# A change to a kernel

A Trainium2 kernel in raw Bass. Each change is traced through the code before it is run; then its result is given, and at the end why.

## The inputs

From the reference program:

~~~python
kernel_name = 'mk_gnn_preln_d4_gnn_r16_283d7e'
~~~

The reference program's inputs, by name, type and shape:

~~~text
x: float32 [3125, 128]
src: int32 [103125]
dst: int32 [103125]
edge_type_8: int32 [103125]
edge_weight: float32 [103125]
node_type_8: int32 [3125]
L0_gnn_W1: float32 [128, 128]
L0_gnn_b1: float32 [128]
L0_gnn_W2: float32 [128, 128]
L0_gnn_b2: float32 [128]
L1_gnn_Wq: float32 [128, 128]
L1_gnn_bq: float32 [128]
L1_gnn_Wk: float32 [128, 128]
L1_gnn_bk: float32 [128]
L1_gnn_Wv: float32 [128, 128]
L1_gnn_bv: float32 [128]
L1_gnn_Ws: float32 [128, 128]
L1_gnn_bs: float32 [128]
L1_gnn_Wg: float32 [384, 1]
L1_gnn_bg: float32 [1]
L1_gnn_gamma: float32 [128]
L1_gnn_beta: float32 [128]
L1_gnn_alpha: float32 []
L2_gnn_Wl1: float32 [128, 128]
L2_gnn_bl1: float32 [128]
L2_gnn_Wr1: float32 [128, 128]
L2_gnn_br1: float32 [128]
L2_gnn_att1: float32 [4, 32]
L2_gnn_b1: float32 [128]
L2_gnn_Wl2: float32 [128, 128]
L2_gnn_bl2: float32 [128]
L2_gnn_Wr2: float32 [128, 128]
L2_gnn_br2: float32 [128]
L2_gnn_att2: float32 [1, 128]
L2_gnn_b2: float32 [128]
L3_gnn_Wk: float32 [2, 8, 128, 128]
L3_gnn_Wq: float32 [2, 8, 128, 128]
L3_gnn_Wv: float32 [2, 8, 128, 128]
L3_gnn_Wa: float32 [2, 8, 128, 128]
L3_gnn_pri: float32 [2, 8, 8]
L3_gnn_Watt: float32 [2, 8, 8, 16, 16]
L3_gnn_Wmsg: float32 [2, 8, 8, 16, 16]
L3_gnn_skip: float32 [2, 8]
L3_gnn_ln_g: float32 [2, 128]
L3_gnn_ln_b: float32 [2, 128]
L3_gnn_Wff: float32 [128, 128]
L3_gnn_bff: float32 [128]
~~~

## The kernel

This version passes the check below. Parts that the changes do not touch are left out, as marked.

~~~python
from contextlib import ExitStack
import numpy as np
import concourse.bass as bass
from concourse import mybir
F32 = mybir.dt.float32
I32 = mybir.dt.int32
BF16 = mybir.dt.bfloat16
ALU = mybir.AluOpType
ACT = mybir.ActivationFunctionType
AX = mybir.AxisListType.X
P = 128
N = 3125
# ... lines 13 to 20 left out
J = 4
GT = GC * J
NT_MAX = (E + NB * (P - 1)) // P
NG = (NT_MAX + GT - 1) // GT
# ... lines 25 to 41 left out
UNITS = GT // 2
ACC_STEPS = 1 + GT
# ... lines 44 to 57 left out
    def wait(self, eng, pass_no, n):
        if isinstance(n, int) and pass_no * self.per_pass + n <= 0:
            return
        eng.wait_ge(self.sem, n + pass_no * self.per_pass)
# ... lines 62 to 75 left out
def build(nc, A, out):
    st = ExitStack()
    with st:
# ... lines 79 to 137 left out
        ps = st.enter_context(nc.psum_tensor("ps", [P, 8, 512], F32))
# ... lines 139 to 145 left out
        rows_here = [[Signal(sem(f"rows_here_{u}{j}"), 64 * ((NG + 1 - u) // 2)) for j in range(J)] for u in range(2)]
        rows3_here = [[Signal(sem(f"rows3_here_{w}{j}"), 64 * ((NG + 2 - w) // 3)) for j in range(J)] for w in range(3)]
        rows4_here = [[Signal(sem(f"rows4_here_{w}{j}"), 64 * ((NG + 3 - w) // 4)) for j in range(J)] for w in range(4)]
        gate = sem("gate")
        NCH = NG * J
# ... lines 151 to 184 left out
        excol_ready = Signal(sem("exp_columns_ready"), NG)
        exv_ready = Signal(sem("weighted_rows_ready"), NCH)
        p_ready = Signal(sem("partial_ready"), UNITS * NG)
        acc_step = Signal(sem("acc_step"), ACC_STEPS * NG)
        env = Shared()
        env.acc, env.acc_step, env.added, env.ends_back, env.back_ready, env.blkK = acc, acc_step, added, ends_back, back_ready, blkK
# ... lines 191 to 195 left out
        env.ewE, env.exT, env.ex_ready, env.excol_ready, env.exv, env.exv_ready = ewE, exT, ex_ready, excol_ready, exv, exv_ready
# ... lines 197 to 204 left out
        env.oht_made, env.oht_ready, env.onesF, env.p0_ready, env.p_ready = oht_made, oht_ready, onesF, p0_ready, p_ready
        env.prod, env.prod_ready = prod, prod_ready
        env.ps, env.r_at, env.relE, env.rflat, env.rows, env.rows_here = ps, r_at, relE, rflat, rows, rows_here
# ... lines 208 to 233 left out
    rflat, oh, small, ps = e.rflat, e.oh, e.small, e.ps
# ... lines 235 to 327 left out
    sem, ps, onesF = e.sem, e.ps, e.onesF
# ... lines 329 to 405 left out
    rflat, oh, small, ps, w = e.rflat, e.oh, e.small, e.ps, e.wts
# ... lines 407 to 416 left out
    R = small[:, 32:64]
# ... lines 418 to 563 left out
def static(s, below):
    return isinstance(s, int) and s < below
def gather_rows(nc, e, block, pass_no, table, home, free, free_before, here, buffers, ways):
    @block.gpsimd
    def _(pool):
        def group(s, w, q):
            v = w % buffers
            e.idx_ready.wait(pool, pass_no, s + 1)
            for t in range(GT):
                if t % GC == 0 and not static(s, buffers):
                    free.wait(pool, pass_no - free_before, J * (s - buffers) + t // GC + 1)
# ... lines 575 to 582 left out
def weighted_pass(nc, e):
    V, ps = nc.vector, e.ps
# ... lines 585 to 587 left out
    with nc.Block() as block:
# ... lines 589 to 595 left out
        def _(sp):
            def slot(s, u, q):
                sp.wait_ge(e.oh_ready, J * (s + 1))
                sp.dma_start(e.oh_d[bass.ds(s * P, P), :], e.oh[:, u, :, :].rearrange("p t n -> p (t n)")).then_inc(e.oh_kept[u], 16)
                sp.wait_ge(e.oht_ready, J * (s + 1))
# ... lines 601 to 607 left out
        def _(act):
            def slot(s, u, q):
                stored(act, u, q)
                for j in range(J):
                    act.wait_ge(e.oht_made, J * s + j + 1)
                    nc.scalar.activation(e.ohT[:, u, j * GC * P:(j + 1) * GC * P], ps[:, BT + j % 2, :], ACT.Copy).then_inc(e.oht_ready, 1)
                    e.rows_here[u][j].wait(act, 0, 64 * (q + 1))
                    if not static(s, 2):
                        e.p0_ready.wait(act, 0, J * (s - 2) + j + 1)
# ... lines 617 to 624 left out
        def _(dve):
            def onehots(s, u, q):
                stored(dve, u, q)
                if not static(s, 2):
                    e.p0_ready.wait(dve, 0, J * (s - 1))
                for j in range(J):
# ... lines 631 to 633 left out
            def add(s, u):
                for j in range(J):
                    bs = sum_places(nc, e, s * GT + GC * j, GC)
                    e.p0_ready.wait(dve, 0, J * s + j + 1)
# ... lines 638 to 654 left out
        def _(pe):
            def turn(s, u, j):
                pe.wait_ge(e.oh_ready, J * s + j + 1)
                if not (static(s, 1) and j < 2):
                    pe.wait_ge(e.oht_ready, J * s + j - 1)
# ... lines 660 to 662 left out
            def slot(s, u, q):
                turn(s, u, 0)
                for j in range(J):
                    if j + 1 < J:
                        turn(s, u, j + 1)
                    e.rows_weighed.wait(pe, 0, J * s + j + 1)
                    if j >= 2:
                        e.added.wait(pe, 0, GT * s + GC * (j - 1))
                    elif not static(s, 2):
# ... lines 672 to 679 left out
def attention_pass(nc, e, no, H, table, width, index, scale, gat):
    V, ps = nc.vector, e.ps
    a_no = no - 1
# ... lines 683 to 709 left out
    def home(v, j):
        if not gat and v == 2:
            return spare[j].rearrange("p (t d) -> p t d", d=width)
        at = (v * J + j) * GC * width
# ... lines 714 to 718 left out
    with nc.Block() as block:
# ... lines 720 to 724 left out
        def _(sp):
            def turned_onehots(s, u):
                if not static(s, 2):
                    e.z_ready.wait(sp, a_no, J * (s - 1))
                    e.column_kept.wait(sp, a_no, s - 1)
                sp.dma_start(e.ohT[:, u, :], e.oht_d[bass.ds(s * P, P), :]).then_inc(e.oht_here[u].sem, 16)
            def onehots(s, u):
                if not static(s, 2):
                    e.p_ready.wait(sp, a_no, UNITS * (s - 1))
                sp.dma_start(e.oh[:, u, :, :].rearrange("p t n -> p (t n)"), e.oh_d[bass.ds(s * P, P), :]).then_inc(e.oh_here[u].sem, 16)
            def flags(s, u):
                if not static(s, 2):
# ... lines 737 to 752 left out
        def _(act):
# ... lines 754 to 756 left out
            def keep_scores(s):
                e.turned_ready.wait(act, a_no, s + 1)
                if not static(s, 1):
# ... lines 760 to 767 left out
            def exp_columns(s):
                e.back_ready.wait(act, a_no, s + 1)
                nc.scalar.activation(exvH[:, :, :, hs], exE, ACT.Copy).then_inc(e.excol_ready.sem, 1)
            def slot(s, w, qw, cur=True, chain=True, weigh=True, ahead=True):
                u, q = two(w, qw)
                if weigh:
# ... lines 774 to 781 left out
            for s in range(ways):
                slot(s, s, 0, chain=s > 0, weigh=s > 1)
            turns(slot, ways, NG - 1, ways)
            slot(NG - 1, (NG - 1) % ways, (NG - 1) // ways, ahead=False)
            slot(NG, NG % ways, NG // ways, cur=False)
            slot(NG + 1, (NG + 1) % ways, (NG + 1) // ways, cur=False, chain=False)
        @block.vector
        def _(dve):
            def product(s, w, qw, j):
                c, k = J * s + j, j % 2
                v, qv = buffer(w, qw)
                e.z_ready.wait(dve, a_no, c + 1)
                here[v][j].wait(dve, here_no, 64 * (qv + 1))
                if not (static(s, 1) and j < 2):
                    e.score_ready.wait(dve, a_no, c - 1)
                V.tensor_tensor(e.prod[:, k, :].rearrange("p (g d) -> p g d", d=D), home(v, j)[:, :, 0:D],
                                ps[:, BZ + k, :].rearrange("p (g d) -> p g d", d=D), ALU.add if gat else ALU.mult).then_inc(e.prod_ready.sem, 1)
            def leaky(s, j):
                if gat:
                    e.prod_ready.wait(dve, a_no, J * s + j + 1)
                    pr = e.prod[:, j % 2, :]
                    V.scalar_tensor_tensor(pr, pr, 0.2, pr, ALU.mult, ALU.max).then_inc(e.leaky_step.sem, 1)
            def weight_att(s, j):
                if gat:
                    e.leaky_step.wait(dve, gat_no, J * s + j + 1)
                    pr = e.prod[:, j % 2, :].rearrange("p (g d) -> p g d", d=D)
                    V.tensor_tensor(pr, pr, att.unsqueeze(1).to_broadcast([P, GC, D]), ALU.mult).then_inc(e.att_step.sem, 1)
            def score(s, j):
                if gat:
                    e.att_step.wait(dve, gat_no, J * s + j + 1)
                else:
                    e.prod_ready.wait(dve, a_no, J * s + j + 1)
                V.tensor_reduce(scE[:, GC * j:GC * (j + 1), :], e.prod[:, j % 2, :].rearrange("p (g h d) -> p g h d", g=GC, h=H),
                                AX, ALU.add).then_inc(e.score_ready.sem, 1)
            def scan_tiles(s, u, q):
                e.sc_kept.wait(dve, a_no, s + 1)
                flags_in(dve, u, q)
                V.tensor_tensor_scan(forward[:, P - 1::-1], e.segF[0:L, u, 0:P], e.scS[0:L, :], -BIG, ALU.add, ALU.max).then_inc(e.scan_step.sem, 1)
                V.tensor_tensor_scan(backward[:, P - 1::-1], e.segF[0:L, u, P:0:-1], e.scS[0:L, P - 1::-1], -BIG, ALU.add, ALU.max)\
                    .then_inc(e.scan_step.sem, 1)
            def turn_ends(s):
                e.scan_step.wait(dve, a_no, 2 * s + 2)
                V.transpose(by_end[0], e.ends[0:LP, :, 0:QUAD]).then_inc(e.ends_turned.sem, 1)
            def chain_forward(s, u):
                e.ends_turned.wait(dve, a_no, s + 1)
                e.carry_kept.wait(dve, a_no, s + 1)
                V.tensor_tensor_scan(chain_flat[1], e.linkF[0:LP, u, 0:2 * RUNS], chain_flat[0], -BIG, ALU.add, ALU.max)\
                    .then_inc(e.chain_step.sem, 1)
            def chain_backward(s, u):
                e.chain_step.wait(dve, a_no, s + 1)
                V.tensor_tensor_scan(chain_flat[2][:, 2 * RUNS - 1::-1], e.linkF[0:LP, u, 2 * RUNS:0:-1], chain_flat[1][:, 2 * RUNS - 1::-1],
                                     -BIG, ALU.add, ALU.max).then_inc(e.chain_ready.sem, 1)
            def hand_back_ends(s):
                e.chain_ready.wait(dve, a_no, s + 1)
                V.tensor_tensor(e.fall[0:LP, :], e.chainG[0:LP, :, 0], e.chainY[0:LP, :, 0], ALU.subtract).then_inc(e.fall_ready.sem, 1)
                V.tensor_copy(e.chainX[0:LP, :, 0], e.chainY[0:LP, :, 2 * GT]).then_inc(e.carry_kept.sem, 1)
                V.transpose(endMax, by_end[1]).then_inc(e.ends_back.sem, 1)
            def open_drop(s):
                e.fall_ready.wait(dve, a_no, s + 1)
                V.tensor_tensor(e.drop[0:LP, :, :], e.fall[0:LP, :].unsqueeze(1).to_broadcast([LP, P // QUAD, 2]),
                                bc(e.ident[0:LP, 0:P:QUAD], 2), ALU.mult).then_inc(e.drop_ready.sem, 1)
            def max_forward(s, u):
                e.ends_back.wait(dve, a_no, s + 1)
                V.tensor_tensor_scan(e.segM[0:L, 0, :], e.segF[0:L, u, 0:P], e.scS[0:L, :], e.endMax[0:L, 0, 0:1], ALU.add, ALU.max)\
                    .then_inc(e.max_step.sem, 1)
            def max_backward(s, u):
                e.max_step.wait(dve, a_no, 2 * s + 1)
                if gat and not static(s, 1):
                    e.back_ready.wait(dve, a_no, s)
                V.tensor_tensor_scan(e.segM[0:L, 1, P - 1::-1], e.segF[0:L, u, P:0:-1], e.segM[0:L, 0, P - 1::-1], e.endMax[0:L, 1, 0:1],
                                     ALU.add, ALU.max).then_inc(e.max_step.sem, 1)
            def less_maximum(s):
                e.max_step.wait(dve, a_no, 2 * s + 2)
                V.tensor_tensor(e.shiftS[0:L, :], e.scS[0:L, :], e.segM[0:L, 1, :], ALU.subtract).then_inc(e.shifted.sem, 1)
            def rescale(s, u, b):
                e.scale_ready.wait(dve, a_no, s + 1)
                e.acc_step.wait(dve, a_no, ACC_STEPS * s)
                a = e.acc[:, bass.ds(b, HW)].rearrange("p (h c) -> p h c", h=H)
                V.tensor_tensor(a, a, bc(e.dropE[:, u, 0:H], W), ALU.mult).then_inc(e.acc_step.sem, 1)
            def last_maxima(s):
                if gat:
                    V.tensor_tensor(exvT[:, :, HW:PW], mxE, bc(e.lastE[:, bass.ds(s * GT, GT)], H), ALU.mult)
            def weigh(s, v, j):
                V.tensor_tensor(exvH[:, GC * j:GC * (j + 1), :, 0:hs],
# ... lines 866 to 872 stand in the diff
                at = 256 * (t % 2)
                V.tensor_tensor(a, a, ps[:, BP + (t // 2) % 4, at:at + PW], ALU.add).then_inc(e.acc_step.sem, 1)
            def blocks_of(s, first):
                return sum_places(nc, e, GT * s + first, 8)
            def slot(s, w, qw, cur=True, chain=True, weighs=True, late=True, index_on=True):
                r, p, o = s - 1, s - 2, s - 3
                v, rq = two(*place(w, qw, ways, -1))
                vp = (w - 2) % buffers
                if index_on:
                    keep_index(nc, e, index, s + buffers - 2, vp)
                def late_adds(n, m):
                    if late:
                        for k in range(n, m):
# ... lines 886 to 891 stand in the diff
                late_adds(3, 5)
                if chain:
                    turn_ends(r)
                late_adds(5, 8)
# ... lines 896 to 905 stand in the diff
                    product(s, w, qw, 0)
                if chain:
                    chain_backward(r, v)
                if cur:
                    leaky(s, 0)
                if chain:
                    hand_back_ends(r)
                if cur:
                    weight_att(s, 0)
                if chain:
                    open_drop(r)
                if cur:
                    score(s, 0)
                if weighs:
                    for t in range(3):
                        add(p, t, bp[t])
                if cur:
                    product(s, w, qw, 1)
                if weighs:
                    add(p, 3, bp[3])
                if cur:
                    leaky(s, 1)
                if cur:
                    weight_att(s, 1)
                    score(s, 1)
                if chain:
                    max_forward(r, v)
                    max_backward(r, v)
                    less_maximum(r)
                if weighs:
                    add(p, 4, bp[4])
                if cur:
                    product(s, w, qw, 2)
                if weighs:
                    add(p, 5, bp[5])
                if cur:
                    leaky(s, 2)
                    weight_att(s, 2)
                if weighs:
                    add(p, 6, bp[6])
                if cur:
                    score(s, 2)
                if weighs:
                    add(p, 7, bp[7])
                if cur:
                    product(s, w, qw, 3)
                    leaky(s, 3)
                    weight_att(s, 3)
                    score(s, 3)
            V.memset(e.chainX[0:LP, :, 0:1], -BIG).then_inc(e.carry_kept.sem, 1)
            for s in range(buffers):
                keep_index(nc, e, index, s, s)
            for s in range(ways):
                slot(s, s, 0, chain=s > 0, weighs=s > 1, late=s > 2, index_on=s > 1)
            turns(slot, ways, NG - buffers + 2, ways)
            for s in range(NG - buffers + 2, NG):
                slot(s, s % ways, s // ways, index_on=False)
            for n in range(3):
                slot(NG + n, (NG + n) % ways, (NG + n) // ways, cur=False, chain=n < 1, weighs=n < 2, index_on=False)
        @block.tensor
        def _(pe):
            def dst_rows(s, w, qw, j, bs):
                u, q = two(w, qw)
                c, k = J * s + j, j % 2
                if not (static(s, 1) and j < 2):
                    e.prod_ready.wait(pe, a_no, c - 1)
                for g in range(GC):
                    t = GC * j + g
                    ins = nc.tensor.matmul(ps[:, BZ + k, g * P:(g + 1) * P], e.ohT[:, u, t * P:(t + 1) * P],
                                           kRows[:, bass.ds(bs[t % 8], D)], start=True, stop=True)
                ins.then_inc(e.z_ready.sem, 1)
            def turn_scores(s):
                e.score_ready.wait(pe, a_no, J * (s + 1))
                nc.tensor.transpose(scoresP, e.sc[:, 0:L], e.ident[:, :]).then_inc(e.turned_ready.sem, 1)
            def spread_drop(s):
                e.drop_ready.wait(pe, a_no, s + 1)
                nc.tensor.matmul(dropP, e.onesF[0:LP, :], e.drop[0:LP, :, :].rearrange("p q h -> p (q h)")[:, 0:H], start=True, stop=True)\
                    .then_inc(e.drop_in.sem, 1)
            def turn_back(s):
                e.ex_ready.wait(pe, a_no, s + 1)
                ins = nc.tensor.transpose(ps[:, BE, 0:L], e.exT[0:L, :], e.ident[0:L, 0:L])
                if gat:
                    ins = nc.tensor.transpose(ps[:, BE, 128:128 + L], e.segM[0:L, 1, :], e.ident[0:L, 0:L])
                ins.then_inc(e.back_ready.sem, 1)
            def sums(s, u, q, n):
                if n == 0:
# ... lines 992 to 998 stand in the diff
                    ins = nc.tensor.matmul(ps[:, BP + n % 4, 256 * g:256 * g + PW], e.oh[:, u, t, :], exvT[:, t, :], start=True, stop=True)
                ins.then_inc(e.p_ready.sem, 1)
            def blocks_of(s, first):
                return row_places(nc, e, kRows, GT * s + first, 8)
            def slot(s, w, qw, cur=True, chain=True, weighs=True, ahead=True):
                r, p = s - 1, s - 2
                u, pq = two(*place(w, qw, ways, -2))
                wn, qn = place(w, qw, ways, 1)
                if weighs:
                    e.oh_here[u].wait(pe, a_no, 16 * (pq + 1))
                if cur:
                    bs = blocks_of(s, 8)
                if weighs:
                    for n in range(4):
                        sums(p, u, pq, n)
                if chain:
                    spread_drop(r)
                if cur:
                    dst_rows(s, w, qw, 2, bs)
                if weighs:
                    sums(p, u, pq, 4)
                    sums(p, u, pq, 5)
                if cur:
                    dst_rows(s, w, qw, 3, bs)
                if weighs:
                    sums(p, u, pq, 6)
                    sums(p, u, pq, 7)
                if chain:
                    turn_back(r)
                if cur and ahead:
                    un, un_q = two(wn, qn)
                    e.oht_here[un].wait(pe, a_no, 16 * (un_q + 1))
                    bn = blocks_of(s + 1, 0)
                    dst_rows(s + 1, wn, qn, 0, bn)
                if cur:
                    turn_scores(s)
                if cur and ahead:
                    dst_rows(s + 1, wn, qn, 1, bn)
            e.oht_here[0].wait(pe, a_no, 16)
            b0 = blocks_of(0, 0)
            for j in range(2):
                dst_rows(0, 0, 0, j, b0)
            for s in range(ways):
                slot(s, s, 0, chain=s > 0, weighs=s > 1)
            turns(slot, ways, NG - 1, ways)
            slot(NG - 1, (NG - 1) % ways, (NG - 1) // ways, ahead=False)
            slot(NG, NG % ways, NG // ways, cur=False)
            slot(NG + 1, (NG + 1) % ways, (NG + 1) // ways, cur=False, chain=False)
class Stage:
    def __init__(self, e, name):
        self.e, self.name, self.sems = e, name, {}
    def __getitem__(self, what):
        if what not in self.sems:
            self.sems[what] = self.e.nc.alloc_semaphore(name=f"{self.name}_{what}")
        return self.sems[what]
    def __enter__(self):
        return self
    def __exit__(self, *_):
        self.e.nc.clear_and_free_semaphores(list(self.sems.values()))
        self.e.nc.all_engine_barrier()
def load_row(nc, eng, dst, src, done):
    n = dst.shape[1]
    eng.dma_start(dst, src.rearrange("(a n) -> a n", a=1).to_broadcast([P, n])).then_inc(done, 16)
def over(ap, n=NB):
    return ap.unsqueeze(1).to_broadcast([P, n, ap.shape[1]])
def project(nc, e, block, S, tag, parts, nout):
    turned, copied, done, taken, ready = (S[f"{tag}_{w}"] for w in ("turned", "copied", "done", "taken", "ready"))
    np_ = len(parts)
    at_hand = S[f"{tag}_at_hand"]
    @block.gpsimd
    def _(pool):
        pool.wait_ge(ready, 1)
        def body(b, k, first):
            if not first:
                pool.wait_ge(turned, b - 1)
            for n, (nodes, _) in enumerate(parts):
                ins = nc.gpsimd.tensor_copy(e.prod[:, k, n * P:(n + 1) * P], nodes[:, bass.ds(b, 1), :].rearrange("p b d -> p (b d)"))
            ins.then_inc(at_hand, 1)
        over_blocks(pool, body)
    @block.tensor
# ... lines 1079 to 1170 left out
    S = Stage(e, "n0")
# ... lines 1172 to 1187 left out
    S = Stage(e, "n1")
# ... lines 1189 to 1245 left out
def gat_projections(nc, A, e, block, S, layer, H):
# ... lines 1247 to 1260 left out
    def on_dve(dve, c):
        dve.wait_ge(S["w"], 16 * 5)
        V.memset(e.small[:, 0:1], 0.0).then_inc(S["p_ready"], 1)
# ... lines 1264 to 1278 left out
    S = Stage(e, "n2")
# ... lines 1280 to 1329 left out
    S = Stage(e, "n3")
# ... lines 1331 to 1378 left out
        self.nc, self.e, self.S, self.tag, self.col, self.block_of, self.made = nc, e, S, tag, col, block_of, made
# ... lines 1380 to 1431 left out
def l3_stage(nc, A, e, name, done, to_come, out):
    S = Stage(e, name)
# ... lines 1434 to 1444 left out
    with S, nc.Block() as block:
# ... lines 1446 to 1637 left out
        def _(dve):
# ... lines 1639 to 1656 left out
            def from_gat(i, k):
# ... lines 1658 to 1666 left out
                elif k == 1:
# ... lines 1668 to 1671 left out
                elif k == 2:
# ... lines 1673 to 1679 left out
            def from_layer(i, k):
# ... lines 1681 to 1688 left out
                elif k == 1:
# ... lines 1690 to 1699 left out
                elif k == 2:
# ... lines 1701 to 1793 left out
~~~

## The check

Each version is built for the chip and then run in the instruction-level simulator with its race detector on. The run must end, and the outputs must be finite and agree with the reference within bounds. A version can fail by a data race, a semaphore race, a deadlock, NaN or inf, wrong values, a read of memory that it has not written, or a refusal by the build. The simulator fills memory that was never written with NaN and refuses most reads of bytes that still belong to an earlier tile. The race detector takes semaphore waits and drains, with what follows from them, as order. Queue order serves between TensorE's matmuls and transposes, except in the row-tile case below; on another engine it does not order a compute instruction's write after an earlier compute instruction's read, whatever the distance. It also counts as data races, when nothing orders them, two engines on one PSUM bank and 32-partition quadrant, reads included; two matmuls from different row tiles of one tiling mode into one bank and quadrant; and two Pool instructions in which different Q7 cores both read or both write the same 16 partitions, the cores being counted from each operand's start partition. A wait on an engine's compute instruction covers its earlier compute instructions. Most reads of SBUF or PSUM bytes last written under another tensor's name are refused, padding included.

## Change 1, to the kernel above

~~~diff
--- before.py
+++ after.py
@@ -866,7 +866,7 @@
                                 home(v, j)[:, :, vrow:vrow + D].rearrange("p g (h d) -> p g h d", h=H),
                                 bc(exE[:, GC * j:GC * (j + 1), :], hs), ALU.mult).then_inc(e.exv_ready.sem, 1)
             def add(s, t, b):
-                if t % 2 == 0:
+                if t % 2 == 0 and t < 8:
                     e.p_ready.wait(dve, a_no, UNITS * s + t // 2 + 1)
                 e.acc_step.wait(dve, a_no, ACC_STEPS * s + 1 + t)
                 a = e.acc[:, bass.ds(b, PW)]
@@ -886,6 +886,13 @@
                             add(o, 8 + k, bb[k])
                 if late:
                     bb = blocks_of(o, 8)
+                if weighs:
+                    e.excol_ready.wait(dve, a_no, p + 1)
+                    if late:
+                        e.p_ready.wait(dve, a_no, UNITS * (o + 1))
+                    last_maxima(p)
+                    for j in range(J):
+                        weigh(p, vp, j)
                 late_adds(0, 3)
                 if chain:
                     scan_tiles(r, v, rq)
@@ -896,10 +903,6 @@
                 if weighs:
                     bp = blocks_of(p, 0)
                     rescale(p, w % 2, bp[0])
-                    e.excol_ready.wait(dve, a_no, p + 1)
-                    last_maxima(p)
-                    for j in range(J):
-                        weigh(p, vp, j)
                 if chain:
                     chain_forward(r, v)
                 if cur:
@@ -992,7 +995,9 @@
                     e.exv_ready.wait(pe, a_no, J * s + 1)
                 elif n == 2:
                     e.exv_ready.wait(pe, a_no, J * (s + 1))
-                elif n == 4 or n == 6:
+                if n in (0, 2) and not static(s, 1):
+                    e.acc_step.wait(pe, a_no, ACC_STEPS * (s - 1) + 1 + 2 * (n + 6))
+                if n == 4 or n == 6:
                     e.acc_step.wait(pe, a_no, ACC_STEPS * s + 1 + 2 * (n - 2))
                 for g in range(2):
                     t = 2 * n + g
~~~

### Trace

1. The hunks, in order.
 - `add`: the `p_ready` wait now happens only for even t below 8.
 - DVE `slot`: `excol_ready` wait, `last_maxima(p)` and four `weigh(p, vp, j)` move ahead of `late_adds(0, 3)`, with a new wait `p_ready >= UNITS*(o+1)` when `late`. Touches `exvT`, `exv_ready`, PSUM `exE`/`mxE`.
 - The same block leaves its old place after `rescale`.
 - PE `sums`: the `elif` becomes `if`; for n 0 and 2 with s≥1 a new wait on `acc_step`. Touches banks `BP + n % 4`.

2. Constants: GT=16 (J=4, `UNITS = GT // 2`=8 products of two tiles, implied by `for n in range(4)` up to `sums(p,u,pq,7)` and adds up to 8+k), so ACC_STEPS=17 and GC=4. Unit n writes bank BP+n%4, halves at 0 and 256; `add(t)` reads bank (t//2)%4, so t=0,1 and 8,9 share bank BP.

3. Does the removed wait for t≥8 leave late adds unordered after their matmuls? Late adds in slot s are group o=s-3, t=8..15, needing `p_ready` up to 8o+8. The new wait `p_ready >= UNITS * (o + 1)` under `late` covers all. It sits inside `if weighs`. Tail: n=0 (slot NG): weighs, late. n=1 (slot NG+1): weighs n<2, late. n=2 (slot NG+2): `weighs=n < 2` is False, `late` stays True, so o=NG-1 and `late_adds` run with no `p_ready` wait.

4. Is slot NG+2's gap closed otherwise? DVE's last earlier `p_ready` wait is in slot NG+1: `add(p, 6)` with p=NG-1, `UNITS*(NG-1)+4`. Then `add(p,7)`. Adds 8..15 of group NG-1 wait only for `acc_step >= 17*(NG-1)+1+t`, which the DVE's own adds raise. Units 4..7 of NG-1 come from PE `sums(p, u, pq, 4..7)` in PE slot NG+1. Unit 4 waits `acc_step >= 17s+1+4`, i.e. adds 0..3 done. PE then writes bank BP while DVE moves on.

5. Could another wait supply the order in slot NG+2? With `cur=False, chain=False, weighs=False, index_on=False`, printed calls are `blocks_of(o, 8)`, a `sum_places` lookup of block offsets from the left-out helper, and the late adds. `sum_places` takes `nc, e, index, count` and reads places; its role in slot NG+2 was already separate from `p_ready`. Nothing printed there waits on PE products. So add 8 reads `ps[:, BP, 0:PW]` with nothing to order it after unit 4's matmul, and likewise units 5 to 7.

6. Do neighbouring facts delay the detector's finding? The detector counts unordered access regardless of timing. The matmul for unit 7 waits `acc_step >= 17s+1+8` (adds 0..7), which is just when add 8 also becomes issuable. So units 6 and 7 (n=6 waits 17s+9) truly run concurrently with adds 8 onwards: add 12 reads unit 6, whose start needs add 7's completion. A PSUM access by DVE beside TensorE on one bank and quadrant is a collision in the Trainium skill's PSUM page.

7. Earlier failure: does the moved wait deadlock? In slot s DVE weighs p=s-2 after waiting `p_ready >= 8(s-2)`, all units of o=s-3. PE issues units of o in its slot s-1: units 6,7 wait acc_step 17o+9, adds 0..7 of o. Those are in DVE slot s-1 (p=s-3). Satisfied. But PE slot s-1 before units 6 and 7 has `dst_rows(s-1, .., 3)`, which waits `prod_ready >= 4(s-1)+2`, that is product 1 of slot s-1, earlier on DVE. Closes.

8. New PE wait, n=0, group s: `acc_step >= 17(s-1)+13`, adds through t=11 of s-1, in DVE late adds of slot s+2, three of which precede `scan_tiles`. PE group s runs in slot s+2. `late_adds(0,3)`, (3,5) reach t=12; the count after add 11 is 17(s-1)+1+12. DVE there needs `scan_tiles` with `sc_kept` and so on for r=s+1, from `turn_scores(s+1)` in PE slot s+1, already issued. n=2: needs 17(s-1)+17, all adds; `late_adds(5,8)` follows `turn_ends`, ahead of `rescale`. PE's `spread_drop` sits after, but rescale's need of it comes after the late adds. Closes.

9. Bank reuse: unit 0 rewrites BP after adds 8,9; unit 1 rewrites BP+1 after adds 10,11; units 2,3 after all. The +13 and +17 counts cover them. Early `weigh` overwrites `exvT` of p-1 only after `p_ready 8(o+1)`, so all readers are done; slot 2 has no earlier group. `exE` of p needs `excol_ready p+1`, already kept. Closes.

10. Weighing: the one gap is the drained slot NG+2, where the wait inside `if weighs` is skipped and adds 8..15 of the last group lost their own. It is a PE-write against DVE-read race on banks BP..BP+3, certain in the detector on every schedule. Wrong values or a NaN could only follow from the same gap. Forecast: a data race in the last tail slot.

Verdict before the run: it fails with a data race (chance of passing: 5 in 100).

### Result

The version failed with a data race.

~~~text
PsumBankConflict: PSUM bank conflict (core 0): DVE READ(ps) and the earlier PE WRITE(ps) both use PSUM bank 4, partitions 0-31, and nothing orders them: the earlier instruction is PE instruction #3676 and engine DVE is only synchronized with PE instructions through #3674.
Prior Instruction I-37228 :  PE Matmult out=[dt.float32@ps_set+2304:[[4096, 128], [1, 132]]] in=[dt.float32@weighted_rows_set+1188:[[2176, 128], [1, 132]], dt.float32@onehot_set+3200:[[4096, 128], [1, 128]]] start_tensor_calc=True stop_tensor_calc=True tile_size=(128, 128) tile_position=(0, 0)  update:S[partial_ready]++1
Current Instruction I-29527 : DVE TensorTensor wait:S[acc_step]>=876 out=[dt.float32@acc_set:R[DVE_tmp_29496][[3400, 128], [1, 132]]] in=[dt.float32@acc_set:R[DVE_tmp_29496][[3400, 128], [1, 132]], dt.float32@ps_set+2048:[[4096, 128], [1, 132]]] op=AluOpType.add  update:S[acc_step]++1
~~~

## Trying a fix

Steps 3 to 5 found it. Bank 4 is `BP`; `acc_step` 876 = 17*51 + 1 + 8 is add 8 of group 51, racing PE #3676, unit 4's second matmul. The repair must wait on `p_ready` wherever `late` holds; beside `blocks_of(o, 8)`, one line serves every slot.

~~~diff
--- before.py
+++ after.py
@@ -887,8 +887,7 @@
                 if late:
                     bb = blocks_of(o, 8)
+                    e.p_ready.wait(dve, a_no, UNITS * (o + 1))
                 if weighs:
                     e.excol_ready.wait(dve, a_no, p + 1)
-                    if late:
-                        e.p_ready.wait(dve, a_no, UNITS * (o + 1))
                     last_maxima(p)
                     for j in range(J):
~~~

In slot NG+2 the vector engine now waits for all eight units of the last group before add 8. Units 6 and 7 need only adds 0 to 7, made in slot NG+1, so no cycle forms. Elsewhere the wait still precedes `last_maxima` and `weigh`, which protects `exvT`. The remaining risk is a second fault in a later pass that this stop hid; the printed counts show none. Chance of passing: 93 in 100.

The patched version passed the check.

The run confirms the moved wait and that no second fault was hidden in the simulator; the patched version was not run on a chip. The patch cures the fault and keeps every part of the change. In slot NG+2 it gives up an overlap, since add 8 now waits for all eight units although it reads unit 4 alone. The try's group number 51 assumes pass 0, and `NG` rests on left-out lines.

## Why change 1 failed

The deciding rule, in the check and in the PSUM page of the Trainium skill, is that two engines must not use one bank and quadrant unordered. Before the change, the wait of `add` at every even t protected these reads, in whichever slot it was called. The page reports errors and wrong data when such accesses collide, so a chip has the hazard too; whether timing would hide it was not tried.

The trace in hindsight. The forecast was right. Step 3 decided it by running the tail calls and finding `weighs=n < 2` false with `late` still True; step 4 named the last real wait, unit 3, matching "only through #3674". Step 6 has one false phrase: "unit 7 waits `acc_step >= 17s+1+8`". The code gives that wait to n == 6 alone (n == 4 waits for 17s+1+4); unit 7 only follows unit 6 on the PE queue, and step 7's "units 6,7 wait" repeats the slip without harm. Step 8's "rescale's need of it" does not hold for `spread_drop` of the same slot: that one waits for `open_drop(r)`, which the DVE issues after `rescale(p)`, so `rescale(p)` cannot depend on it. Step 5 leaned on left-out `sum_places`, and the message settles that nothing there ordered PE. The patched version, which keeps the moved weighing and the new PE waits, bears out steps 7 to 9 in the simulator, apart from the phrases just named. The counts in steps 3, 4, 8 and 9 are right, including 17(s−1)+13 and 17(s−1)+17.

To carry over. When per-item waits are merged into one group wait inside a pipelined slot, check each prologue and drain call: under every flag combination in which its consumers run, the new wait must run too, or something else (another wait, an explicit drain or what follows from them) must give the same order.
